# Frequency token mixing, top-1 expert routing, expert feed-forward, residual output

A Trainium2 kernel in raw Bass, and a series of changes to it. Each change is traced through the code, then its result is given.

The kernel runs in three phases over 8 groups of 128 rows. The first phase normalises and mixes each group, picks an expert slot per token, and has gpsimd scatter token rows into `slot_rows`. The second phase walks 8 experts, each in 5 units of 512 slots: the vector and scalar engines split rows into three bf16 parts, the tensor engine runs `turn`, `up` and `down`, the scalar engine runs `take_turned` and `relu`, and gpsimd scatters results to `token_out`. The third phase adds those results to the kept activations, turns them back and stores them. Every engine has its own instruction stream, and counted semaphores order the engines' accesses to the shared SBUF and PSUM buffers.

## The inputs

The reference program's inputs, by name, type and shape:

~~~text
x: float32 [16, 64, 32, 32]
L0_conv_W: float32 [64, 64]
L0_conv_b: float32 [64]
L0_ffn_gate_w: float32 [64, 8]
L0_ffn_gate_b: float32 [8]
L0_ffn_w1: float32 [8, 64, 256]
L0_ffn_b1: float32 [8, 256]
L0_ffn_w2: float32 [8, 256, 64]
L0_ffn_b2: float32 [8, 64]
~~~

## The kernel

This version passes the check below. Parts that the changes do not touch are left out, as marked.

~~~python
import concourse.bass as bass
from concourse import mybir
from contextlib import ExitStack
NB, C, HW = 16, 64, 1024
P = 128
NG = NB // 2
TT = HW // P
S = 2 * TT
E, F = 8, 256
NTOK = NB * HW
CAP = -(-NTOK * 5 // (4 * E))
SLOTS = E * CAP
ROW = C + 2
ST = CAP // P
UT = 4
NU = ST // UT
YB = 5
WP = 3 * F
SIDE = 32
RSQRT_SEED = float(0x5F3759DF)
class Group:
    def __init__(self, loop, offset):
        self.g = 2 * loop + offset
        self.u = offset % 2
        self.half = loop + offset // 2
class Turn:
    def __init__(self, loop, offset, front=True, back=True, ahead=True):
        self.i = 2 * loop + offset
        self.front = Group(loop, offset) if front else None
        self.back = Group(loop, offset - 1) if back else None
        self.ahead = Group(loop, offset + 1) if ahead else None
def unit_at(k, local):
    k, local = k + local // (2 * NU), local % (2 * NU)
    return k, local, 2 * NU * k + local, 2 * k + local // NU, local // NU, local % NU, local % 2
def build(nc, x, conv_w, conv_b, gate_w, gate_b, w1, b1, w2, b2, const, dft, out):
    fp32, bf16, u32, i32 = mybir.dt.float32, mybir.dt.bfloat16, mybir.dt.uint32, mybir.dt.int32
    ALU, ACT, AX = mybir.AluOpType, mybir.ActivationFunctionType, mybir.AxisListType
    slot_rows = nc.dram_tensor("slot_rows", (SLOTS, ROW), fp32, kind="Internal").ap()
    token_out = nc.dram_tensor("token_out", (NTOK, C), fp32, kind="Internal").ap()
    w_parts = nc.dram_tensor("w_parts", (E, P, WP), bf16, kind="Internal").ap()
    b_parts = nc.dram_tensor("b_parts", (3, E, C), bf16, kind="Internal").ap()
    x_rows = x.rearrange("b c h w -> (b c) (h w)")
    out_rows = out.rearrange("b c h w -> (b c) (h w)")
    with ExitStack() as ctx:
        def sb(name, shape, dt=fp32):
            return ctx.enter_context(nc.sbuf_tensor(name, shape, dt))
        def ps(name, shape):
            return ctx.enter_context(nc.psum_tensor(name, shape, fp32))
        def sem(name):
            return ctx.enter_context(nc.semaphore(name))
# ... lines 51 to 77 left out
        ones3 = sb("ones3", [3, P], bf16)
        ident_b = sb("ident_b", [P, P], bf16)
        empty_row = sb("empty_row", [P, ST, ROW])
        zero_row = sb("zero_row", [P, S, C])
# ... lines 82 to 85 left out
        x1 = sb("x1", [P, S, C])
        x1_all = sb("x1_all", [P, NG, HW])
        x1T = sb("x1T", [P, HW])
        sq2 = sb("sq2", [P, S, C])
# ... lines 90 to 117 left out
        start = sb("start", [P, 2, E])
        place = sb("place", [P, 2, E, TT])
        own = sb("own", [P, 2, E, TT])
        rank = sb("rank", [P, S])
        slot_f = sb("slot_f", [P, S])
        over = sb("over", [P, S])
        token_f = sb("token_f", [P, S])
        rows = [sb(f"rows{i}", [P, S, ROW]) for i in range(2)]
        slots = [sb(f"slots{i}", [P, S], u32) for i in range(2)]
        slot_in = [sb(f"slot_in{i}", [P, ST, ROW]) for i in range(2)]
        x_split = [sb(f"x_split{i}", [P, ST, 3, C], bf16) for i in range(2)]
        x_rest = sb("x_rest", [P, ST, C])
        meta = [sb(f"meta{i}", [P, ST, 2]) for i in range(2)]
        xT = [sb(f"xT{i}", [P, 2, 4 * P], bf16) for i in range(2)]
        hid = [sb(f"hid{i}", [P, 2, 4 * P]) for i in range(2)]
        bad = sb("bad", [P, UT, C])
        neg = sb("neg", [P, UT, C])
        pos = sb("pos", [P, UT, C])
        edge = sb("edge", [P, UT, C])
        edge_free = sb("edge_free", [P, 1])
        pool_zero = sb("pool_zero", [P, 1])
        pool_tick = sb("pool_tick", [P, 1])
        ys = [sb(f"ys{i}", [P, UT, C]) for i in range(YB)]
        y_in = [x_in[i][:].rearrange("p (h t c) -> p h t c", h=2, t=TT) for i in range(2)]
        total = [sq1, xn]
        o_sb = [tile[:].rearrange("p s c -> p (s c)") for tile in (mix, sq2)]
        psX = ps("psX", [P, HW])
        psC = ps("psC", [P, HW])
        psD = ps("psD", [P, HW])
        psT = ps("psT", [P, 512])
        psM = ps("psM", [P, 512])
        psTb = psT[:].bitcast(bf16)
        p_freq = psT[0:4 * S, 0:2 * P]
        p_col = psT[0:C, 256:258]
        p_z = psT[0:C, 258:260]
        p_cf = psT[:, 0:P]
        p_sf = psM[:, 0:C]
        p_log = psM[:, P:2 * P]
        p_base = psD[:, 512:512 + 2 * E]
        p_sum = psD[:, 512 + 2 * E:512 + 3 * E]
        centre_in = sem("centre_in")
        const_in = sem("const_in")
        gw_zero = sem("gw_zero")
        zero_set = sem("zero_set")
        eps_set = sem("eps_set")
        ones_set = sem("ones_set")
        pool_ticked = sem("pool_ticked")
        weights_in = sem("weights_in")
        big_in = sem("big_in")
        setup_mm = sem("setup_mm")
        setup_done = sem("setup_done")
        empty_set = sem("empty_set")
        slot_init = sem("slot_init")
        token_init = sem("token_init")
        x_loaded = [sem(f"x_loaded{i}") for i in range(2)]
        x_centred = sem("x_centred")
        x_turned = sem("x_turned")
        squared1 = sem("squared1")
        squared2 = sem("squared2")
        xn_done = sem("xn_done")
        mean_done = sem("mean_done")
        col_mm = sem("col_mm")
        col_done = sem("col_done")
        freq_mm = sem("freq_mm")
        freq_done = sem("freq_done")
        cf_mm = sem("cf_mm")
        cf_exp_done = sem("cf_exp_done")
        sf_mm = sem("sf_mm")
# ... lines 186 to 207 left out
        slots_done = sem("slots_done")
        rows_out = [sem(f"rows_out{i}") for i in range(2)]
        dve_step = sem("dve_step")
        first_slots = sem("first_slots")
# ... lines 212 to 215 left out
        parts_kept = sem("parts_kept")
        x_part1 = sem("x_part1")
        x_left = sem("x_left")
        x_part2 = sem("x_part2")
        x_part3 = sem("x_part3")
        meta_done = sem("meta_done")
        b1_done = sem("b1_done")
        slots_turned = sem("slots_turned")
        xT_done = sem("xT_done")
        hid_mm = sem("hid_mm")
        hid_done = sem("hid_done")
        y_mm = sem("y_mm")
        y_read = sem("y_read")
        y_done = sem("y_done")
        y_out = [sem(f"y_out{i}") for i in range(YB)]
        y_loaded = [sem(f"y_loaded{i}") for i in range(2)]
        total_done = sem("total_done")
        out_turned = sem("out_turned")
        out_copied = sem("out_copied")
        stored = [sem(f"stored{i}") for i in range(2)]
        N_CONST = 2 * 16
        N_WEIGHTS = 6 * 16
        N_BIG = 3 * 16
        N_SETUP = 4
        FIRST_STEPS = 7
        TURN_STEPS = 25
        LAST_STEPS = 18
        SET_STEPS = 4
        A_STEPS = SET_STEPS + FIRST_STEPS + (NG - 1) * TURN_STEPS - 1 + LAST_STEPS
        def wait_past(engine, semaphore, value):
            if not isinstance(value, int) or value > 0:
                engine.wait_ge(semaphore, value)
        def each_turn(engine, body):
            body(Turn(0, 0, back=False))
            body(Turn(0, 1))
            body(Turn(0, 2))
            with engine.Fori(1, NG // 2 - 1) as k:
                for o in range(2):
                    body(Turn(k, 1 + o))
            body(Turn(0, NG - 1, ahead=False))
            body(Turn(0, NG, front=False, ahead=False))
        def each_pair(engine, body):
            body(0, False)
            with engine.Fori(1, E // 2 - 1) as k:
                body(k, False)
            body(E // 2 - 1, True)
        FIRST, OTHERS = slice(0, UT), slice(UT, ST)
        def pieces(k, u, cols):
            return 2 * k + u + (1 if cols.stop == UT else 2)
        block = ctx.enter_context(nc.Block())
        @block.sync
        def _(sp):
# ... lines 268 to 283 left out
            def load_x(k, u):
                sp.wait_ge(x_turned, 2 * k + u + 1)
                sp.dma_start(x_in[u][:], x_rows[bass.ds((2 * k + u + 2) * P, P), :]).then_inc(x_loaded[u], 16)
            for u in range(2):
                load_x(0, u)
            for g in range(NG):
                sp.dma_start(token_out[g * S * P:(g + 1) * S * P, :].rearrange("(p j) c -> p j c", p=P),
                             zero_row[:]).then_inc(token_init, 16)
            for h in range(2):
                sp.dma_start(w1_all[h * C:(h + 1) * C, :, :], w1.rearrange("e d f -> d e f")).then_inc(big_in, 16)
            sp.dma_start(b2_all[:], b2).then_inc(big_in, 16)
            with sp.Fori(1, NG // 2 - 1) as k:
                for u in range(2):
                    load_x(k, u)
# ... lines 298 to 301 left out
            def load_slots(k, u):
                sp.dma_start(slot_in[u][:], slot_rows[bass.ds((2 * k + u) * CAP, CAP), :]
                             .rearrange("(p j) c -> p j c", p=P)).then_inc(slot_loaded[u], 16)
            def load_weights(k, u):
                e = 2 * k + u
                sp.dma_start(wp[u][:], w_parts[bass.ds(e, 1), :, :].rearrange("a p n -> (a p) n")).then_inc(w_loaded[u], 16)
                sp.dma_start(bp[u][:], b_parts[:, bass.ds(e, 1), :].rearrange("p a n -> p (a n)")).then_inc(w_loaded[u], 16)
                sp.dma_start(w2_in[u][:], w2[bass.ds(e, 1), :, :].rearrange("a (h f) c -> f (a h) c", h=2)).then_inc(w_loaded[u], 16)
# ... lines 310 to 312 left out
            for u in range(2):
                sp.wait_ge(rows_out[u], NG // 2 * S * 16)
            first = slot_rows[0:CAP, :].rearrange("(p j) c -> p j c", p=P)
            sp.dma_start(slot_in[0][:, 0:UT, :], first[:, 0:UT, :]).then_inc(first_slots, 16)
# ... lines 317 to 324 left out
            def load_y(g, u):
                sp.dma_start(y_in[u], token_out[bass.ds(g * S * P, S * P), :]
                             .rearrange("(h p t) c -> p h t c", h=2, p=P)).then_inc(y_loaded[u], 16)
            for b in range(YB):
                sp.wait_ge(y_out[b], E * UT * 16)
            for u in range(2):
                load_y(u, u)
            with sp.Fori(0, NG // 2 - 1) as k:
                for u in range(2):
                    sp.wait_ge(total_done, 2 * k + u + 1)
                    load_y(2 * k + u + 2, u)
            for u in range(2):
                sp.wait_ge(stored[u], NG // 2 * 16)
        @block.gpsimd
        def _(pool):
            pool.wait_ge(zero_set, 1)
            pool.wait_ge(slot_init, E * 16)
            def tick():
                nc.gpsimd.tensor_tensor(pool_tick[:], pool_zero[:], pool_zero[:], ALU.add).then_inc(pool_ticked, 1)
            def dispatch(T):
                G = T.back
                if G is None:
                    return
                wait_past(pool, pool_ticked, G.g)
                pool.wait_ge(slots_done, G.g + 1)
                pool.wait_ge(rows_done, G.g + 1)
                pool.wait_ge(numbered, G.g + 1)
                tick()
                for s in range(S):
                    pool.indirect_dma_start(
                        out=slot_rows, out_offset=bass.IndirectOffsetOnAxis(ap=slots[G.u][:, s:s + 1], axis=0),
                        in_=rows[G.u][:, s, :], in_offset=None,
                        bounds_check=SLOTS - 1, oob_is_err=False).then_inc(rows_out[G.u], 16)
            each_turn(pool, dispatch)
            pool.wait_ge(token_init, NG * 16)
            with pool.Fori(0, E // 2) as k:
                for local in range(2 * NU):
                    u, j = local // NU, local % NU
                    pool.wait_ge(pool_ticked, 2 * NU * k + local + NG)
                    pool.wait_ge(y_done, 2 * NU * k + local + 1)
                    tick()
                    ids = meta[u][:].bitcast(u32)
                    for i in range(UT):
                        n = UT * j + i
                        pool.indirect_dma_start(
                            out=token_out, out_offset=bass.IndirectOffsetOnAxis(ap=ids[:, n, 1:2], axis=0),
                            in_=ys[local % YB][:, i, :], in_offset=None,
                            bounds_check=NTOK - 1, oob_is_err=False).then_inc(y_out[local % YB], 16)
        @block.scalar
        def _(act):
            act.preload_act_table_set("natural_log_exp_and_others")
            def square_ahead(G):
                act.wait_ge(x_centred, G.g + 1)
                wait_past(act, squares_summed[0], G.g)
                nc.scalar.activation(sq1[:].rearrange("p s c -> p (s c)"), psC[:], ACT.Square).then_inc(squared1, 1)
            def rough_root(G, norm):
                act.wait_ge(squares_summed[norm], G.g + 1)
                nc.scalar.activation(logvar[norm][:], squares[norm][:], ACT.Ln, bias=eps[norm][:, 0:1],
                                     scale=1.0 / C).then_inc(log_done[norm], 1)
                act.wait_ge(log_done[norm], G.g + 1)
                nc.scalar.activation(root[norm][:], logvar[norm][:], ACT.Exp, scale=-0.5).then_inc(root_done[norm], 1)
            def a_turn(T):
# ... lines 387 to 392 left out
                if T.front:
# ... lines 394 to 396 left out
                    act.wait_ge(cf_col_done, i + 1)
                    nc.scalar.copy(colb[:], cf_col[:].unsqueeze(2).to_broadcast([C, 2, P])).then_inc(colb_done, 1)
                if T.back:
                    act.wait_ge(below_done, i)
# ... lines 401 to 403 left out
                for half in range(2):
                    if T.front:
                        act.wait_ge(x1_turned, 2 * i + half + 1)
                        nc.scalar.copy(x1T[:, 512 * half:512 * (half + 1)], psT[:]).then_inc(x1T_done, 1)
                    if T.ahead and half == 0:
                        rough_root(T.ahead, 0)
                if T.front:
# ... lines 411 to 433 left out
            nc.scalar.copy(bp_all[:, 1, :], b2_all[:]).then_inc(parts_done, 1)
            def split_slots(k, u, part, cols=slice(0, ST)):
                if part == 1:
                    if cols.stop == UT:
                        act.wait_ge(first_slots, 16)
                    else:
                        act.wait_ge(slot_loaded[u], 16 * (k + 1))
                    wait_past(act, slots_turned, (2 * k + u - 1) * NU)
                    nc.scalar.copy(x_split[u][:, cols, 1, :], slot_in[u][:, cols, 0:C]).then_inc(x_part1, 1)
                else:
                    act.wait_ge(x_left, pieces(k, u, cols))
                    nc.scalar.copy(x_split[u][:, cols, 0, :], x_rest[:, cols, :]).then_inc(x_part2, 1)
            def take_turned(k, local):
                k, local, n, e, u, j, w = unit_at(k, local)
                act.wait_ge(slots_turned, n + 1)
                wait_past(act, hid_mm, n - 1)
                nc.scalar.copy(xT[w][:].rearrange("p a n -> p (a n)"), psTb).then_inc(xT_done, 1)
            def relu(k, local):
                k, local, n, e, u, j, w = unit_at(k, local)
                if j == 0:
                    act.wait_ge(b1_done, e + 1)
                act.wait_ge(hid_mm, n + 1)
                wait_past(act, y_mm, n - 1)
                for half in range(2):
                    last = nc.scalar.activation(hid[w][:, half, :], (psX, psC)[w][:, 512 * half:512 * (half + 1)],
                                                ACT.Relu, bias=b1_in[u][:, half:half + 1])
                last.then_inc(hid_done, 1)
            for part in (1, 2):
                split_slots(0, 0, part, FIRST)
            for part in (1, 2):
                split_slots(0, 0, part, OTHERS)
            take_turned(0, 0)
            take_turned(0, 1)
            relu(0, 0)
            def pair(k, last):
                for local in range(2 * NU):
                    if not last or local + 1 < 2 * NU:
                        relu(k, local + 1)
                    if not last or local + 2 < 2 * NU:
                        take_turned(k, local + 2)
                    nk, nu = (k, 1) if local < NU else (k + 1, 0)
                    if local % NU in (0, 1) and not (last and local >= NU):
                        split_slots(nk, nu, 1 + local % NU)
            each_pair(act, pair)
            def c_group(G):
                act.wait_ge(out_turned, G.g + 1)
                nc.scalar.copy(o_sb[G.u].rearrange("q (p t) -> q t p", t=TT),
                               (psX, psC)[G.u][:].rearrange("q (t p) -> q t p", t=TT)).then_inc(out_copied, 1)
                act.wait_ge(out_copied, G.g + 1)
                act.dma_start(out_rows[bass.ds(G.g * P, P), :], o_sb[G.u]).then_inc(stored[G.u], 16)
            for g in range(2):
                c_group(Group(0, g))
            with act.Fori(1, NG // 2) as k:
                for o in range(2):
                    act.wait_ge(stored[o], k * 16)
                    c_group(Group(k, o))
        @block.vector
        def _(dve):
# ... lines 492 to 498 left out
            dve.wait_ge(weights_in, N_WEIGHTS)
            nc.vector.tensor_copy(gb[:], gb8[:].unsqueeze(1).unsqueeze(3).to_broadcast([P, 2, E, TT])).then_inc(dve_step, 1)
            dve.wait_ge(const_in, N_CONST)
            nc.vector.tensor_copy(token_f[:], token_of).then_inc(dve_step, 1)
            nc.vector.memset(ones3[:], 1.0).then_inc(ones_set, 1)
            nc.vector.tensor_copy(ident_b[:], ident).then_inc(ones_set, 1)
            dve.wait_ge(dve_step, SET_STEPS - 1)
            class Steps:
                def __init__(self, base):
                    self.base, self.n = base, 0
                def done(self, instruction):
                    instruction.then_inc(dve_step, 1)
                    self.n += 1
                    return self.n
                def wait(self, n):
                    dve.wait_ge(dve_step, self.base + n)
            def sum_squares(st, i, norm, eps_value):
                nc.vector.tensor_reduce(squares[norm][:], (sq1, sq2)[norm][:], AX.X, ALU.add).then_inc(
                    squares_summed[norm], 1)
                dve.wait_ge(squares_summed[norm], i + 1)
                return st.done(nc.vector.tensor_scalar(variance[norm][:], squares[norm][:], 1.0 / C, eps_value,
                                                       ALU.mult, ALU.add))
            def newton_step(st, i, norm):
                y, q = root[norm][:], newton[norm][:]
                dve.wait_ge(root_done[norm], i + 1)
                st.wait(st.done(nc.vector.tensor_tensor(q, y, y, ALU.mult)))
                st.wait(st.done(nc.vector.scalar_tensor_tensor(q, q, -0.5, variance[norm][:], ALU.mult, ALU.mult)))
                st.wait(st.done(nc.vector.scalar_tensor_tensor(rstd[norm][:], q, 1.5, y, ALU.add, ALU.mult)))
            def over_c(tile):
                return tile.unsqueeze(2).to_broadcast([P, S, C])
            def thc(tile):
                return tile.rearrange("p (t h) c -> p t h c", h=2)
            def ht_e(tile):
                return tile[:].rearrange("p h e t -> p h t e")
            def th(tile):
                return tile[:].rearrange("p (t h) -> p h t", h=2)
            def over_e(tile):
                return th(tile).unsqueeze(2).to_broadcast([P, 2, E, TT])
            def a_turn(T):
                if isinstance(T.i, int) and T.i == 0:
                    st = Steps(SET_STEPS)
                else:
                    st = Steps(SET_STEPS + FIRST_STEPS + TURN_STEPS * (T.i - 1) - (0 if T.front else 1))
                i = T.i
                if T.front:
# ... lines 544 to 549 left out
                    nc.vector.tensor_tensor(mean_q[:], mean_n[:].unsqueeze(1).to_broadcast([P, 4, S]),
                                            own_q.unsqueeze(2).to_broadcast([P, 4, S]), ALU.mult).then_inc(mean_split, 1)
                if T.back:
                    dve.wait_ge(squared2, 2 * i)
                    sum_squares(st, i - 1, 1, 1e-5)
                if T.back:
                    u = T.back.u
                    newton_step(st, i - 1, 1)
                    wait_past(dve, rows_out[u], T.back.half * S * 16)
                    nc.vector.tensor_tensor(rows[u][:, :, 0:C], psD[:].rearrange("p (s c) -> p s c", c=C),
                                            over_c(rstd[1][:]), ALU.mult).then_inc(rows_done, 1)
# ... lines 561 to 589 left out
                if T.front:
                    dve.wait_ge(sf_mm, i + 1)
                    nc.vector.tensor_tensor(
                        sf_all[:], p_sf.rearrange("p (h q t) -> p h q t", h=2, q=4),
                        own_q.unsqueeze(1).unsqueeze(3).to_broadcast([P, 2, 4, TT]), ALU.mult).then_inc(sf_read, 1)
                    dve.wait_ge(sf_read, i + 1)
                    st.wait(st.done(nc.vector.tensor_reduce(th(sf), sf_all[:].rearrange("p h q t -> p h t q"),
# ... lines 597 to 612 left out
                if T.back:
                    dve.wait_ge(base_mm, i)
                    st.wait(st.done(nc.vector.tensor_tensor(
                        start[:], p_base.rearrange("p (h e) -> p h e", h=2),
                        carry[:].unsqueeze(1).to_broadcast([P, 2, E]), ALU.add)))
                    nc.vector.tensor_tensor(carry[:], carry[:], p_sum, ALU.add).then_inc(base_read, 1)
                    st.wait(st.done(nc.vector.tensor_tensor(
                        place[:], run[:], start[:].unsqueeze(3).to_broadcast([P, 2, E, TT]), ALU.add)))
                    st.wait(st.done(nc.vector.tensor_tensor(own[:], place[:], hot[:], ALU.mult)))
                    st.wait(st.done(nc.vector.tensor_reduce(th(rank), ht_e(own), AX.X, ALU.add)))
# ... lines 623 to 644 left out
            nc.vector.tensor_tensor(bp_all[:, 2, :], b2_all[:], bp_all[:, 1, :], ALU.subtract).then_inc(parts_left, 1)
            def split_slots(k, u, part, cols=slice(0, ST)):
                if part == 1:
                    dve.wait_ge(x_part1, pieces(k, u, cols))
                    wait_past(dve, x_part3, pieces(k, u, cols) - 1)
                    nc.vector.tensor_tensor(x_rest[:, cols, :], slot_in[u][:, cols, 0:C], x_split[u][:, cols, 1, :],
                                            ALU.subtract).then_inc(x_left, 1)
                else:
                    dve.wait_ge(x_part2, pieces(k, u, cols))
                    nc.vector.tensor_tensor(x_split[u][:, cols, 2, :], x_rest[:, cols, :], x_split[u][:, cols, 0, :],
                                            ALU.subtract).then_inc(x_part3, 1)
            def note(k, u):
                e = 2 * k + u
                dve.wait_ge(slot_loaded[u], 16 * (k + 1))
                for b in range(YB):
                    wait_past(dve, y_out[b], (e - 1) * UT * 16)
                nc.vector.tensor_copy(meta[u][:], slot_in[u][:, :, C:C + 2]).then_inc(meta_done, 1)
            def bias_ahead(k, u):
                nc.vector.tensor_copy(b1_in[u][:], b1_cols[:, bass.ds((2 * k + u) * 2, 2)]).then_inc(b1_done, 1)
            def scaled(k, local, st):
                k, local, n, e, u, j, w = unit_at(k, local)
                b = local % YB
                y = ys[b]
                dve.wait_ge(y_mm, n + 1)
                dve.wait_ge(meta_done, e + 1)
                wait_past(dve, y_out[b], e * UT * 16)
                nc.vector.tensor_tensor(
                    y[:], psD[:, 512 * w:512 * w + UT * C].rearrange("p (i c) -> p i c", c=C),
                    meta[u][:, UT * j:UT * (j + 1), 0:1].to_broadcast([P, UT, C]), ALU.mult).then_inc(y_read, 1)
            def guard(k, local, st):
                k, local, n, e, u, j, w = unit_at(k, local)
                y = ys[local % YB]
                dve.wait_ge(y_read, n + 1)
                nc.vector.tensor_scalar(bad[:], y[:], 0.0, 0.0, ALU.mult, ALU.not_equal)
                nc.vector.tensor_scalar(neg[:], y[:], 0.0, -1e4, ALU.is_lt, ALU.mult)
                st.wait(st.done(nc.vector.tensor_scalar(pos[:], y[:], 0.0, 1e4, ALU.is_gt, ALU.mult)))
                st.wait(st.done(nc.vector.tensor_tensor(edge[:], neg[:], pos[:], ALU.add)))
            def replace(k, local):
                k, local, n, e, u, j, w = unit_at(k, local)
                flat = "p i c -> p (i c)"
                nc.vector.copy_predicated(ys[local % YB][:].rearrange(flat), bad[:].bitcast(u32).rearrange(flat),
                                          edge[:].rearrange(flat)).then_inc(y_done, 1)
            for cols in (FIRST, OTHERS):
                for part in (1, 2):
                    split_slots(0, 0, part, cols)
            bias_ahead(0, 0)
            note(0, 0)
            def pair(k, last):
                for local in range(2 * NU):
                    st = Steps(A_STEPS + 2 * (2 * NU * k + local))
                    scaled(k, local, st)
                    guard(k, local, st)
                    nk, nu = (k, 1) if local < NU else (k + 1, 0)
                    ahead = not (last and local >= NU)
                    if ahead and local % NU in (0, 1):
                        split_slots(nk, nu, 1 + local % NU)
                    else:
                        nc.vector.memset(edge_free[:], 0.0)
                    replace(k, local)
                    if ahead and local % NU == 0:
                        bias_ahead(nk, nu)
                    if ahead and local % NU == 4:
                        note(nk, nu)
            each_pair(dve, pair)
            def c_group(G):
                dve.wait_ge(y_loaded[G.u], 16 * (G.half + 1))
                wait_past(dve, out_turned, G.g - 1)
                nc.vector.tensor_tensor(
                    total[G.u][:].rearrange("p (t h) c -> p h t c", h=2),
                    x1_all[:, bass.ds(G.g, 1), :].rearrange("p a (t h c) -> p (a h) t c", t=TT, h=2),
                    y_in[G.u], ALU.add).then_inc(total_done, 1)
            for g in range(2):
                dve.wait_ge(y_loaded[g], 16)
                nc.vector.tensor_tensor(
                    total[g][:].rearrange("p (t h) c -> p h t c", h=2),
                    x1_all[:, g, :].rearrange("p (t h c) -> p h t c", t=TT, h=2),
                    y_in[g], ALU.add).then_inc(total_done, 1)
            with dve.Fori(1, NG // 2) as k:
                for o in range(2):
                    c_group(Group(k, o))
        @block.tensor
        def _(pe):
            def pixels(G):
                return x_in[G.u][:].rearrange("q (p t) -> q t p", t=TT)
            def centre_ahead(G, half):
                if half == 0:
                    pe.wait_ge(x_loaded[G.u], 16 * (G.half + 1))
                    wait_past(pe, xn_done, G.g)
                for t in range(half * TT // 2, (half + 1) * TT // 2):
                    last = nc.tensor.matmul(psC[:, t * P:(t + 1) * P], pixels(G)[:, t, :], centre, start=True, stop=True)
                if half == 1:
                    last.then_inc(x_centred, 1)
            def a_turn(T):
                i = T.i
                if T.front:
                    pe.wait_ge(xn_done, i + 1)
                    wait_past(pe, x1T_done, 2 * i)
                    for h in range(2):
                        last = nc.tensor.matmul(p_col[:, h:h + 1], xn[0:1, h, :], ones[0:1, 0:1], start=True, stop=True)
                    last.then_inc(col_mm, 1)
                if T.back:
                    pe.wait_ge(sf_read, i)
                    for t in range(TT):
                        last = nc.tensor.matmul(p_log[:, t * 2 * E:(t + 1) * 2 * E], x1T[:, t * P:(t + 1) * P], cgw[:],
                                                start=True, stop=True)
                    last.then_inc(logits_mm, 1)
                if T.ahead:
                    centre_ahead(T.ahead, 0)
                if T.front:
                    pe.wait_ge(mean_split, i + 1)
                    pe.wait_ge(col_done, i + 1)
                    nc.tensor.matmul(p_freq, mean_q[:].rearrange("p q s -> p (q s)"), dft_rows, start=True, stop=True)
                    nc.tensor.matmul(p_z, cwT[:], col[:], start=True, stop=True).then_inc(freq_mm, 1)
                if T.ahead:
                    centre_ahead(T.ahead, 1)
                if T.front:
                    wait_past(pe, x1_done, i)
                    for t in range(TT):
                        last = nc.tensor.transpose(psX[:, t * P:(t + 1) * P], pixels(T.front)[:, t, :], ident)
                    last.then_inc(x_turned, 1)
                    pe.wait_ge(freq_done, i + 1)
                    wait_past(pe, logits_read, i)
                    for a in range(2):
                        last = nc.tensor.matmul(p_sf, row_freq[:, a * P:(a + 1) * P], dft_cols[:, a, :],
                                                start=(a == 0), stop=(a == 1))
                    last.then_inc(sf_mm, 1)
# ... lines 771 to 775 left out
                if T.back:
                    pe.wait_ge(run_done, i)
                    pe.wait_ge(rows_done, i)
                    counts = run[:].rearrange("p h e t -> p (h e) t")[:, :, TT - 1]
                    nc.tensor.matmul(p_base[:, 0:E], before, counts[:, 0:E], start=True, stop=True)
                    nc.tensor.matmul(p_base[:, E:], before, counts[:, E:], start=True, stop=False)
                    nc.tensor.matmul(p_base[:, E:], ones, counts[:, 0:E], start=False, stop=True)
                    nc.tensor.matmul(p_sum, ones, counts[:, 0:E], start=True, stop=False)
                    nc.tensor.matmul(p_sum, ones, counts[:, E:], start=False, stop=True).then_inc(base_mm, 1)
                if T.front:
                    pe.wait_ge(x1_done, i + 1)
                    def turn_half(half):
                        for a in range(TT // 2):
                            t = half * TT // 2 + a
                            last = nc.tensor.transpose(psT[:, a * P:(a + 1) * P],
                                                       x1[:, 2 * t:2 * t + 2, :].rearrange("p s c -> p (s c)"), ident)
                        last.then_inc(x1_turned, 1)
                    def centre_half(half):
                        for t in range(half * TT // 2, (half + 1) * TT // 2):
                            last = nc.tensor.matmul(psD[:, t * P:(t + 1) * P], x1T[:, t * P:(t + 1) * P], centre,
                                                    start=True, stop=True)
                        last.then_inc(x1_centred, 1)
                    turn_half(0)
# ... lines 799 to 808 left out
            pe.wait_ge(weights_in, N_WEIGHTS)
            nc.tensor.matmul(psM[:, 0:2 * E], centre, gw[:], start=True, stop=True).then_inc(setup_mm, 1)
            nc.tensor.transpose(psM[0:C, 64:64 + C], cw[:], ident[0:C, 0:C]).then_inc(setup_mm, 1)
            nc.tensor.matmul(psM[0:C, 128:129], cb[:], ones[0:1, 0:1], start=True, stop=True).then_inc(setup_mm, 1)
            nc.tensor.transpose(psM[:, 256:256 + 2 * E], b1_rows[:], ident[0:2 * E, 0:2 * E]).then_inc(setup_mm, 1)
            pe.wait_ge(setup_done, N_SETUP)
            each_turn(pe, a_turn)
            def turn(k, local):
                k, local, n, e, u, j, w = unit_at(k, local)
                if isinstance(n, int) and n == 0:
                    pe.wait_ge(x_part3, 1)
                elif isinstance(n, int) and n == 1:
                    pe.wait_ge(x_part3, 2)
                elif j == 0:
                    pe.wait_ge(x_part3, e + 2)
                wait_past(pe, xT_done, n)
                for kind in range(2):
                    for i in range(UT):
                        at = 512 * kind + P * i
                        last = nc.tensor.transpose(psTb[:, at:at + P],
                                                   x_split[u][:, UT * j + i, kind:kind + 2, :]
                                                   .rearrange("p a c -> p (a c)"), ident_b[:])
                last.then_inc(slots_turned, 1)
            def up(k, local):
                k, local, n, e, u, j, w = unit_at(k, local)
                if j == 0:
                    pe.wait_ge(w_loaded[u], 48 * (k + 1))
                pe.wait_ge(xT_done, n + 1)
                wait_past(pe, hid_done, n - 1)
                for half in range(2):
                    for part in range(3):
                        at = F * part + P * half
                        last = nc.tensor.matmul((psX, psC)[w][:, 512 * half:512 * (half + 1)], wp[u][:, at:at + P],
                                                xT[w][:, part // 2, :], start=(part == 0), stop=(part == 2))
                last.then_inc(hid_mm, 1)
            def down(k, local):
                k, local, n, e, u, j, w = unit_at(k, local)
                pe.wait_ge(hid_done, n + 1)
                wait_past(pe, y_read, n - 1)
                for i in range(UT):
                    o = psD[:, 512 * w + C * i:512 * w + C * (i + 1)]
                    nc.tensor.matmul(o, ones3[:], bp[u][:], start=True, stop=False)
                    for half in range(2):
                        last = nc.tensor.matmul(o, hid[w][:, half, P * i:P * (i + 1)], w2_in[u][:, half, :],
                                                start=False, stop=(half == 1))
                last.then_inc(y_mm, 1)
            pe.wait_ge(ones_set, 2)
            turn(0, 0)
            turn(0, 1)
            up(0, 0)
            def pair(k, last):
                for local in range(2 * NU):
                    if not last or local + 1 < 2 * NU:
                        up(k, local + 1)
                    if not last or local + 2 < 2 * NU:
                        turn(k, local + 2)
                    down(k, local)
            each_pair(pe, pair)
            def c_group(G):
                pe.wait_ge(total_done, G.g + 1)
                for t in range(TT):
                    last = nc.tensor.transpose((psX, psC)[G.u][:, t * P:(t + 1) * P],
                                               total[G.u][:, 2 * t:2 * t + 2, :].rearrange("p s c -> p (s c)"), ident)
                last.then_inc(out_turned, 1)
            for g in range(2):
                c_group(Group(0, g))
            with pe.Fori(1, NG // 2) as k:
                for o in range(2):
                    pe.wait_ge(out_copied, 2 * k + o - 1)
                    c_group(Group(k, o))
_INS = ["x", "L0_conv_W", "L0_conv_b", "L0_ffn_gate_w", "L0_ffn_gate_b", "L0_ffn_w1", "L0_ffn_b1", "L0_ffn_w2",
        "L0_ffn_b2"]
def constants():
    import numpy as np
# ... lines 883 to 905 left out
def kernel(**inputs):
# ... lines 907 to 913 left out
    for name, a in [(n, inputs[n]) for n in _INS] + [("const", const), ("dft", dft)]:
        a = _np.ascontiguousarray(a)
        arrays[f"in_{name}_dram"] = a
        args.append(nc.dram_tensor(f"in_{name}_dram", a.shape, _mybir.dt.from_np(a.dtype), kind="ExternalInput").ap())
    args.append(nc.dram_tensor("out_dram", (NB, C, 32, 32), _mybir.dt.float32, kind="ExternalOutput").ap())
# ... lines 919 to 922 left out
~~~

## The check

Each version is built for the chip and then run in the instruction-level simulator with its race detector on. The run must end, and the outputs must be finite and agree with the reference within bounds. A version can fail by a data race (a PSUM bank conflict among them), a semaphore race, a deadlock, NaN or inf, wrong values, a read of memory that it has not written, or a refusal by the build. The simulator fills memory that was never written with NaN and refuses most reads of bytes that still belong to an earlier tile.

## Change 1, to the kernel above

~~~diff
--- before.py
+++ after.py
@@ -234,6 +234,7 @@
         out_copied = sem("out_copied")
         stored = [sem(f"stored{i}") for i in range(2)]
         N_CONST = 2 * 16
+        WARM = 16
         N_WEIGHTS = 6 * 16
         N_BIG = 3 * 16
         N_SETUP = 4
@@ -460,11 +461,11 @@
                 last.then_inc(hid_done, 1)
             for part in (1, 2):
                 split_slots(0, 0, part, FIRST)
-            for part in (1, 2):
-                split_slots(0, 0, part, OTHERS)
             take_turned(0, 0)
+            split_slots(0, 0, 1, OTHERS)
+            relu(0, 0)
+            split_slots(0, 0, 2, OTHERS)
             take_turned(0, 1)
-            relu(0, 0)
             def pair(k, last):
                 for local in range(2 * NU):
                     if not last or local + 1 < 2 * NU:
@@ -853,11 +854,19 @@
                                                 start=False, stop=(half == 1))
                 last.then_inc(y_mm, 1)
             pe.wait_ge(ones_set, 2)
+            pe.wait_ge(rows_out[1], (NG // 2 * S - 4) * 16)
+            for _ in range(WARM):
+                nc.tensor.matmul(psX[:, 0:512], ident_b[:], xT[0][:, 0, :], start=True, stop=True)
             turn(0, 0)
+            up(0, 0)
             turn(0, 1)
-            up(0, 0)
             def pair(k, last):
                 for local in range(2 * NU):
+                    if isinstance(k, int) and k == 0 and local == 0:
+                        down(0, 0)
+                        up(0, 1)
+                        turn(0, 2)
+                        continue
                     if not last or local + 1 < 2 * NU:
                         up(k, local + 1)
                     if not last or local + 2 < 2 * NU:
~~~

The change adds warm-up matmuls on the tensor engine behind a wait on rows_out[1], and reorders the first turn, up, down, take_turned, relu and OTHERS split_slots calls. Two things are to be checked: whether xT[0] has been written before the warm-up matmuls read it, and whether relu(0, 0) can get b1_done without the vector engine first needing an x_part2 that scalar issues later.

`xT[0]` comes from `xT = [sb(f"xT{i}", [P, 2, 4 * P], bf16) for i in range(2)]`, and the line that fills it is the scalar copy from `psTb` in `take_turned`. `take_turned(0, 0)` first waits for `slots_turned` at 1, which the last transpose of `turn(0, 0)` gives. On the tensor engine the 16 warm-up matmuls stand before `turn(0, 0)`, and their waits, `ones_set` at 2 and `rows_out[1]` at 960, follow no write of `xT[0]`. The first warm-up therefore reads `xT[0][:, 0, :]` before anything has written it.

`relu(0, 0)` waits for `b1_done` at 1. The vector engine issues `bias_ahead(0, 0)` behind its OTHERS part 2, which waits for `x_part2` at 2; the scalar engine has given 1 and issues the second behind `relu(0, 0)`. That is a closed circle, a second fault.

It is met later: the scalar engine reaches `relu(0, 0)` only through `take_turned(0, 0)`, whose `slots_turned` lies behind the warm-ups. The unwritten read stops the version first.

Verdict: it reads memory that it has not written, or goes out of bounds.

Result: the version read memory that it had not written, or went out of bounds.

~~~text
RuntimeError: Attempt to read data for sbuf tensor xT0 (id: 96) accessed memory that's uninitialized
~~~

## Change 2, to the kernel above

~~~diff
--- before.py
+++ after.py
@@ -136,6 +136,7 @@
         edge = sb("edge", [P, UT, C])
         edge_free = sb("edge_free", [P, 1])
         pool_zero = sb("pool_zero", [P, 1])
+        pool_mark = sb("pool_mark", [P, 1])
         pool_tick = sb("pool_tick", [P, 1])
         ys = [sb(f"ys{i}", [P, UT, C]) for i in range(YB)]
         y_in = [x_in[i][:].rearrange("p (h t c) -> p h t c", h=2, t=TT) for i in range(2)]
@@ -161,6 +162,7 @@
         zero_set = sem("zero_set")
         eps_set = sem("eps_set")
         ones_set = sem("ones_set")
+        all_sent = sem("all_sent")
         pool_ticked = sem("pool_ticked")
         weights_in = sem("weights_in")
         big_in = sem("big_in")
@@ -234,6 +236,7 @@
         out_copied = sem("out_copied")
         stored = [sem(f"stored{i}") for i in range(2)]
         N_CONST = 2 * 16
+        WARM = 16
         N_WEIGHTS = 6 * 16
         N_BIG = 3 * 16
         N_SETUP = 4
@@ -356,6 +359,7 @@
                         in_=rows[G.u][:, s, :], in_offset=None,
                         bounds_check=SLOTS - 1, oob_is_err=False).then_inc(rows_out[G.u], 16)
             each_turn(pool, dispatch)
+            nc.gpsimd.memset(pool_mark[:], 0.0).then_inc(all_sent, 1)
             pool.wait_ge(token_init, NG * 16)
             with pool.Fori(0, E // 2) as k:
                 for local in range(2 * NU):
@@ -684,10 +688,10 @@
                 flat = "p i c -> p (i c)"
                 nc.vector.copy_predicated(ys[local % YB][:].rearrange(flat), bad[:].bitcast(u32).rearrange(flat),
                                           edge[:].rearrange(flat)).then_inc(y_done, 1)
+            bias_ahead(0, 0)
             for cols in (FIRST, OTHERS):
                 for part in (1, 2):
                     split_slots(0, 0, part, cols)
-            bias_ahead(0, 0)
             note(0, 0)
             def pair(k, last):
                 for local in range(2 * NU):
@@ -853,11 +857,20 @@
                                                 start=False, stop=(half == 1))
                 last.then_inc(y_mm, 1)
             pe.wait_ge(ones_set, 2)
+            pe.wait_ge(all_sent, 1)
+            for _ in range(WARM):
+                nc.tensor.matmul(psX[:, 0:4 * P], ident_b[:], ident_b[:].unsqueeze(1).to_broadcast([P, 4, P]),
+                                 start=True, stop=True)
             turn(0, 0)
+            up(0, 0)
             turn(0, 1)
-            up(0, 0)
             def pair(k, last):
                 for local in range(2 * NU):
+                    if isinstance(k, int) and k == 0 and local == 0:
+                        down(0, 0)
+                        up(0, 1)
+                        turn(0, 2)
+                        continue
                     if not last or local + 1 < 2 * NU:
                         up(k, local + 1)
                     if not last or local + 2 < 2 * NU:
~~~

The change adds warm-up matmuls gated by a new all_sent mark from gpsimd, moves bias_ahead(0, 0) before the first splits, and reorders the tensor engine's first turn, up and down calls. Two things are to be checked: whether every earlier read of psX has finished when the warm-up matmuls write it, and whether the new tensor order and the unchanged take_turned and relu order form no cycle of waits.

The last transposes into `psX` belong to the front of turn 7. `wait_past(pe, x1_done, i)` is the line that frees `psX` for a next turn, and later in turn 7 the tensor engine passes `pe.wait_ge(x1_done, i + 1)`, a count of 8. The closing turn has `front=False` and writes no `psX`. The warm-ups thus find the buffer free. Their operand `ident_b` is covered by `ones_set` at 2, and `all_sent` follows gpsimd's eight dispatches, which wait for nothing of the second phase. The Trainium skill's page "TensorE: Matmul & The Clock Gate" states that matmuls complete in program order, so `up(0, 0)` with `start=(part == 0)` overwrites the warm-up product.

In the new order `up(0, 0)` needs `xT_done` 1, given by `take_turned(0, 0)` after `turn(0, 0)`. `turn(0, 1)` needs `x_part3` 2, given by splits that precede every `take_turned`. `take_turned(0, 1)` then has `slots_turned` 2, and `relu(0, 0)` has `hid_mm` 1 and `b1_done` 1. `down(0, 0)` takes `hid_done` 1, `up(0, 1)` and `turn(0, 2)` take `xT_done` 2, and `relu(0, 1)` takes `hid_mm` 2. Each wait points to an earlier step, so no circle forms.

Verdict: it passes the check.

Result: the version passed the check.

## Change 3, on top of change 2

~~~diff
--- before.py
+++ after.py
@@ -464,11 +464,11 @@
                 last.then_inc(hid_done, 1)
             for part in (1, 2):
                 split_slots(0, 0, part, FIRST)
-            for part in (1, 2):
-                split_slots(0, 0, part, OTHERS)
             take_turned(0, 0)
+            split_slots(0, 0, 1, OTHERS)
+            relu(0, 0)
+            split_slots(0, 0, 2, OTHERS)
             take_turned(0, 1)
-            relu(0, 0)
             def pair(k, last):
                 for local in range(2 * NU):
                     if not last or local + 1 < 2 * NU:
@@ -692,6 +692,7 @@
             for cols in (FIRST, OTHERS):
                 for part in (1, 2):
                     split_slots(0, 0, part, cols)
+            bias_ahead(0, 0)
             note(0, 0)
             def pair(k, last):
                 for local in range(2 * NU):
~~~

The change moves scalar's take_turned(0, 0) and relu(0, 0) ahead of parts of the OTHERS split, and adds a bias_ahead(0, 0) after the vector engine's first splits. Two things are to be checked: whether relu(0, 0) can finish without the OTHERS pieces that scalar issues after it, and whether each b1_done count relu waits for implies that its b1_in is written and not being rewritten.

`relu(0, 0)` waits for `b1_done` 1 and `hid_mm` 1. The first `bias_ahead(0, 0)` precedes all vector splits. `hid_mm` 1 comes from `up(0, 0)`, which needs `xT_done` 1, then `slots_turned` 1, then `x_part3` 1, the FIRST piece alone. Nothing in this chain uses the OTHERS `x_part2`, so `relu(0, 0)` finishes.

`b1_in[0]` is now written twice for expert 0: `b1_done` becomes 1 before the splits and 2 after the OTHERS part 2. `relu(0, 1)` reads `b1_in[0]` as bias, but its `j` is 1, so it takes no `b1_done` wait; it waits for `hid_mm` 2. That count leads back through `up(0, 1)`, `xT_done` 2, `slots_turned` 2 and `turn(0, 1)` to `x_part3` 2, the vector instruction directly in front of the second copy. The chain ends one instruction short, so the second write of `b1_in[0]` and this read are unordered.

Both copies take the same two columns of `b1_cols`, so a chip would read equal values; the check refuses the unordered access itself, a data race on `b1_in[0]`.

Verdict: it fails with a data race.

Result: the version failed with a data race.

~~~text
RaceCondition: Single-core race (core 0)
READ(b1_in0) without proper synchronization with prior op WRITE(b1_in0) which is DVE instruction #349, but this READ is only synchronized with DVE instructions through #348.
Prior Instruction I-2041 : DVE TensorCopy out=[dt.float32@b1_in0_set:[[2, 128], [1, 2]]] in=[dt.float32@b1_cols_set:[[16, 128], [1, 2]]]  update:S[b1_done]++1
Current Instruction I-1036 : ACT Activation wait:S[hid_mm]>=2 out=[dt.float32@hid1_set:[[1024, 128], [1, 512]]] in=[dt.float32@psC_set:[[1024, 128], [1, 512]], dt.float32@b1_in0_set:[[2, 128], [1, 1]], 1, 0] func=ActivationFunctionType.Relu 
~~~

## Change 4, on top of change 2

~~~diff
--- before.py
+++ after.py
@@ -464,11 +464,11 @@
                 last.then_inc(hid_done, 1)
             for part in (1, 2):
                 split_slots(0, 0, part, FIRST)
-            for part in (1, 2):
-                split_slots(0, 0, part, OTHERS)
             take_turned(0, 0)
+            split_slots(0, 0, 1, OTHERS)
+            relu(0, 0)
+            split_slots(0, 0, 2, OTHERS)
             take_turned(0, 1)
-            relu(0, 0)
             def pair(k, last):
                 for local in range(2 * NU):
                     if not last or local + 1 < 2 * NU:
@@ -857,10 +857,9 @@
                                                 start=False, stop=(half == 1))
                 last.then_inc(y_mm, 1)
             pe.wait_ge(ones_set, 2)
-            pe.wait_ge(all_sent, 1)
+            pe.wait_ge(rows_out[1], (NG // 2 * S - 4) * 16)
             for _ in range(WARM):
-                nc.tensor.matmul(psX[:, 0:4 * P], ident_b[:], ident_b[:].unsqueeze(1).to_broadcast([P, 4, P]),
-                                 start=True, stop=True)
+                nc.tensor.matmul(psX[:, 0:512], ident_b[:], xT[0][:, 0, :], start=True, stop=True)
             turn(0, 0)
             up(0, 0)
             turn(0, 1)
~~~

The change reorders scalar's first take_turned, relu and OTHERS split_slots calls, and makes the warm-up matmuls wait on rows_out[1] instead of all_sent and read xT[0] as moving operand. Two things are to be checked: whether xT[0] has been written before the warm-up matmuls read it, and whether rows_out[1] has a well-defined meaning at the awaited count while later scatters may still increment it.

The line that fills `xT[0]` is `nc.scalar.copy(xT[w][:].rearrange("p a n -> p (a n)"), psTb)` in `take_turned`. For unit 0 it waits for `slots_turned` at 1, and the last transpose of `turn(0, 0)` gives that count. The tensor engine issues all 16 warm-ups ahead of `turn(0, 0)`, so the writer cannot start until they are past. The first warm-up reads `xT[0][:, 0, :]` with no write behind it.

Odd groups issue 4 × 16 = 64 scatters on `rows_out[1]`, 1024 in all, and the wait is for 960. Before the last of these groups the vector engine waited for 768, so the other 192 come from 16 scatters that share the semaphore. The Trainium skill's page "DMA: Bandwidth & Descriptors" says such an intermediate value does not show which data has landed. The warm-ups touch no scattered row, SP's slot loads wait for the full 1024, and this gate orders nothing for `xT[0]`.

On a chip the stale product in `psX` would be overwritten by `up(0, 0)` with `start=True`; the simulator's rule on unwritten memory is what breaks first.

Verdict: it reads memory that it has not written, or goes out of bounds.

Result: the version read memory that it had not written, or went out of bounds.

~~~text
RuntimeError: Attempt to read data for sbuf tensor xT0 (id: 96) accessed memory that's uninitialized
~~~
